# A change to a kernel

A Trainium2 kernel in raw Bass. Each change is traced through the code before it is run; then its result is given, and at the end why.

## The inputs

From the reference program:

~~~python
kernel_name = 'mk_perceiver_d1_seqx_r4_3e5853'
~~~

The reference program's inputs, by name, type and shape:

~~~text
x: float32 [16, 64, 256]
ctx_1024: float32 [16, 256, 256]
mask_BxS2_bk0: bool [16, 256]
L0_xattn_Wq: float32 [256, 256]
L0_xattn_Wkv: float32 [256, 512]
L0_xattn_Wproj: float32 [256, 256]
L0_xattn_bproj: float32 [256]
L0_attn_norm_w: float32 [256]
L0_attn_norm_b: float32 [256]
L0_attn_in_proj_w: float32 [1024, 256]
L0_attn_conv_w: float32 [512, 1, 4]
L0_attn_conv_b: float32 [512]
L0_attn_x_proj_w: float32 [33, 512]
L0_attn_dt_w: float32 [512, 1]
L0_attn_dt_b: float32 [512]
L0_attn_A_log: float32 [512, 16]
L0_attn_D_skip: float32 [512]
L0_attn_out_proj_w: float32 [256, 512]
L0_ffn_w_gate: float32 [1024, 256]
L0_ffn_w_up: float32 [1024, 256]
L0_ffn_w_down: float32 [256, 1024]
~~~

## The kernel

This version passes the check below. Parts that the changes do not touch are left out, as marked.

~~~python
from contextlib import ExitStack
import concourse.bass as bass
from concourse import mybir
ALU = mybir.AluOpType
ACT = mybir.ActivationFunctionType
AX = mybir.AxisListType.X
F32 = mybir.dt.float32
BF16 = mybir.dt.bfloat16
U8 = mybir.dt.uint8
P = 128
B, L, D = 16, 64, 256
LK = 256
H, HD = 16, 16
KD = D // P
NT = B * L // P
TK = 2 * LK
UNITS = 8
DI, DS, DC = 512, 16, 4
NC = DI // P
TG = 512
NG = B * L // TG
SG = TG // L
FI = 1024
NFI = FI // P
EPS = 1e-5
HUGE = 3.4028234663852886e38
QSCALE = HD ** -0.5
# ... lines 28 to 34 stand in the diff
NH, GT = 2, TG // P
HN = DS // NH
HU = 2 * HN * L
NHU = NG * NC * NH * GT
NSLOT = NG * NC * NH
RING_H, RING_X = 3, 5
LAG_ACC = 3
PE, ACTE, DVE, POOL, SP = "tensor", "scalar", "vector", "pool", "sync"
LAG_TURN, LAG_VALUES = 1, 2
LAG_INVERT, LAG_COPY_ODD, LAG_COPY_EVEN = 1, 3, 3
PE_KEYS0, PE_KEYS1, PE_QUERIES_IN, PE_QUERIES, PE_VALS0 = 0, 2, 2, 3, 4
PE_VALS1, PE_PROJECT, PE_SCAN_IN = 5, 3, 6
# ... lines 47 to 54 stand in the diff
        self.i, self.c, self.par = i, c, c % 2
        self.t = i * 2 + c
        self.half = i + c // 2
    def step(self, n):
        return Tile(self.i, self.c + n)
def build(nc, x, ctx_t, mask, wq, wkv, wproj, bproj, vecs, cons, win, wall, wout, wg, wu, wd, out):
    with ExitStack() as ctx:
        def sb(name, shape, dt=F32):
            return ctx.enter_context(nc.sbuf_tensor(name, shape, dt))
        from_one = {e: [] for e in (PE, ACTE, DVE, POOL, SP)}
        def sem(name, by=None):
            s = ctx.enter_context(nc.semaphore(name))
            if by is not None:
                from_one[by].append(s)
            return s
        con = sb("con", [P, NCON])
        vec = sb("vec", [P, NVEC])
        ident = con[:, CON_ID:CON_ID + P]
# ... lines 73 to 75 left out
        resid = sb("resid", [P, NT, D])
        xnt = sb("xnt", [P, KD, NT * P])
# ... lines 78 to 84 left out
        y1 = sb("y1", [P, D])
        z = sb("z", [P, D])
        xn3 = sb("xn3", [P, D])
        win_sb = sb("win_sb", [P, KD, 2 * DI])
        wall_sb = sb("wall_sb", [P, NC, P])
        wout_sb = sb("wout_sb", [P, NC, D])
# ... lines 91 to 98 left out
        xipad = sb("xipad", [P, 2, SG, L + DC - 1])
        yz = sb("yz", [P, 2, TG])
        bsb = yz[:, 1]
        o_even = yz[:, 0, 0:D].rearrange("p (g q) -> p g q", g=4)
        att = yz[:, 0, D:2 * D].rearrange("p (g q) -> p g q", g=4)
        btmp = sb("btmp", [P, TG])
        bc3 = sb("bc3", [P, TG], BF16)
        bc_hi2 = sb("bc_hi2", [P, TG], BF16)
        bt = sb("bt", [P, GT, NH, HN])
        wgq = sb("wgq", [P, KD, FI], BF16)
        wuq = sb("wuq", [P, KD, FI], BF16)
        wdq = sb("wdq", [P, NFI, D], BF16)
        wsum = sb("wsum", [P, 3])
        wmean = sb("wmean", [P, 3])
        winv = sb("winv", [P, 3])
# ... lines 114 to 120 stand in the diff
        ctx_sb = first_use(10240, 2048).rearrange("p (a k n) -> p a k n", a=2, k=KD)
        maskf = first_use(12288, 1024).rearrange("p (a n) -> p a n", a=2)
        pt_sb = first_use(13312, 2048).rearrange("p (u a q) -> p u a q", u=4, a=4)
        wraw = [first_use(15360 + 2048 * n, 2048) for n in range(3)]
        wkv_sb = first_use(21504, 1024).rearrange("p (k n) -> p k n", k=KD)
        wq_sb = first_use(22528, 512).rearrange("p (k n) -> p k n", k=KD)
# ... lines 127 to 133 stand in the diff
        cb = both[:, 8192:16384].rearrange("p (h t n) -> p h t n", h=NH, t=GT)
        bd = both[:, 16384:20480].rearrange("p (h t n) -> p h t n", h=NH, t=GT)
        h_sb = both[:, 20480:23552].rearrange("p (k n) -> p k n", k=RING_H)
        ut = both[:, 23552:25600].rearrange("p (i s d) -> p i s d", i=2, s=SG)
        f_h = [u_sb[:, k, 0:D] for k in range(2)]
        f_hi = [u_sb[:, k, D:2 * D] for k in range(2)]
        f_hqb = [btmp[:, P * k:P * (k + 1)].bitcast(BF16) for k in range(2)]
        f_hqtb = [btmp[:, P * (2 + k):P * (3 + k)].bitcast(BF16).rearrange("p (k t) -> p k t", k=KD)
                  for k in range(2)]
        f_s = [sb(f"f_s{k}", [P, 16]) for k in range(2)]
        f_sg = [xc[:, 2 * k:2 * k + 2].rearrange("p a t -> p (a t)") for k in range(2)]
# ... lines 145 to 154 left out
        def bank(k, n=1):
            return ps[:, 512 * k:512 * (k + n)]
        o_ps = bank(4)
        o_view = o_ps.rearrange("p (g r q) -> p g r q", g=4, r=2)
        loaded_kv, loaded_first = sem("loaded_kv"), sem("loaded_first")
        loaded_mask = sem("loaded_mask")
        loaded = sem("loaded")
        loaded2 = sem("loaded2")
        wraw_loaded = sem("wraw_loaded")
        ctx_loaded = [sem("ctx_loaded0"), sem("ctx_loaded1")]
        passed = sem("passed")
        consts = sem("consts")
        ln_stats = [sem(f"ln_stats{n}", DVE) for n in range(3)]
        ln_mv = [sem(f"ln_mv{n}", DVE) for n in range(3)]
        ln_ve = [sem(f"ln_ve{n}", POOL) for n in range(3)]
        ln_rstd = [sem(f"ln_rstd{n}", POOL) for n in range(3)]
# ... lines 171 to 182 stand in the diff
        expd = sem("expd", ACTE)
        rden_ready = sem("rden_ready", DVE)
        normed = sem("normed", POOL)
        pt_ready = sem("pt_ready", PE)
        pt_in_sb = [sem("pt_in_sb0", ACTE), sem("pt_in_sb1", DVE)]
        pv_done = sem("pv_done", PE)
        o_even_ready, att_ready = sem("o_even_ready", DVE), sem("att_ready", DVE)
        proj_ready, y1_ready = sem("proj_ready", PE), sem("y1_ready", DVE)
        resid_ready = sem("resid_ready", POOL)
        x3t_ready, xnt_ready = sem("x3t_ready", PE), sem("xnt_ready", ACTE)
        w_abs, w_sum, w_mean = sem("w_abs", ACTE), sem("w_sum"), sem("w_mean")
        w_inv, w_step = sem("w_inv"), sem("w_step")
        a_exp, a_ready = sem("a_exp"), sem("a_ready")
        inproj_ready, xi_sb, z_sb = sem("inproj_ready", PE), sem("xi_sb", DVE), sem("z_sb", ACTE)
        pad_zero, conv_step, xc_ready = sem("pad_zero"), sem("conv_step", DVE), sem("xc_ready", ACTE)
        z_silu = sem("z_silu", ACTE)
        pr_ready, bsb_ready, bc_step = sem("pr_ready", PE), sem("bsb_ready", ACTE), sem("bc_step", DVE)
        dt_ready, delta_ready = sem("dt_ready", PE), sem("delta_ready", ACTE)
        bt_ready, bt_sb, bd_ready = sem("bt_ready", PE), sem("bt_sb", DVE), sem("bd_ready", POOL)
        u_ready, ut_ready = sem("u_ready", DVE), sem("ut_ready", PE)
        ut_dve, ut_act = sem("ut_dve", DVE), sem("ut_act", ACTE)
        c_ready, c_dve, c_act = sem("c_ready", PE), sem("c_dve", DVE), sem("c_act", ACTE)
        da_zero, da_ready = sem("da_zero", POOL), sem("da_ready", ACTE)
        db_ready, h_ready = sem("db_ready", PE), sem("h_ready", DVE)
        g_ready, y_seed, y_acc = sem("g_ready", POOL), sem("y_seed", PE), sem("y_acc", PE)
        yz_ready, yzt_ready, yz_sb = sem("yz_ready", DVE), sem("yzt_ready", PE), sem("yz_sb", ACTE)
        outproj_ready, x2_ready = sem("outproj_ready", PE), sem("x2_ready", DVE)
        f_st, f_gu_ready = sem("f_st", DVE), sem("f_gu_ready", DVE)
        f_dve, f_pool, f_hq = sem("f_dve", DVE), sem("f_pool", POOL), sem("f_hq", DVE)
        f_hqt, f_hqt_sb = sem("f_hqt", PE), sem("f_hqt_sb", ACTE)
        f_gate, f_up, f_silu = sem("f_gate", PE), sem("f_up", PE), sem("f_silu", ACTE)
        f_dve2 = sem("f_dve2", DVE)
        f_gq, f_gqt, f_gqt_sb = sem("f_gq", DVE), sem("f_gqt", PE), sem("f_gqt_sb", ACTE)
        f_down, f_out = sem("f_down", PE), sem("f_out", DVE)
# ... lines 217 to 219 left out
        def count(n):
            return (max(n, 0) if isinstance(n, int) else n) + 1
# ... lines 222 to 224 left out
        def lagged(tile, u, lag, first, fn, only=None):
            v = u - lag
            if v >= UNITS or v < 0 and first:
                return
            if only is None or v % 2 == only:
                fn(tile if v >= 0 else tile.step(-1), v % UNITS)
# ... lines 231 to 257 left out
        def ffn_pe(pe, turn_gated, out_proj):
            tb = bank(6).bitcast(BF16)
            tb2 = bank(7).bitcast(BF16)
            def inputs(tile, first=False):
                k = tile.par
# ... lines 263 to 266 left out
                for j in range(KD):
# ... lines 268 to 273 left out
                for n in range(2):
                    for j in range(KD):
                        mm = pe.matmul(bank(4 + n), f_hqtb[k][:, j], wgq[:, j, n * 512:(n + 1) * 512],
                                       start=j == 0, stop=j == KD - 1)
                mm.then_inc(f_gate, 1)
# ... lines 279 to 281 left out
                for n in range(2):
                    for j in range(KD):
                        mm = pe.matmul(bank(n), f_hqtb[k][:, j], wuq[:, j, n * 512:(n + 1) * 512],
                                       start=j == 0, stop=j == KD - 1)
                mm.then_inc(f_up, 1)
            def activations(tile):
                k = tile.par
# ... lines 289 to 295 left out
                for j in range(NFI):
                    mm = pe.matmul(bank(2 + k)[:, 0:D], f_gqtb[k][:, j], wdq[:, j], start=j == 0, stop=j == NFI - 1)
                mm.then_inc(f_down, 1)
            def step(tile, before, nxt, after):
                if nxt:
# ... lines 301 to 315 left out
        def _(sp):
            start(sp, SP)
            sp.dma_start(wkv_sb[:], wkv.rearrange("(k p) n -> p k n", p=P)).then_inc(loaded_kv, 16)
            def load_ctx(tile):
                sp.wait_ge(v_ready[1], count(tile.t - 1))
                sp.dma_start(ctx_sb[:, tile.par], ctx_t[bass.ds(tile.t, 1)].rearrange("a p k n -> (a p) k n")
                             ).then_inc(ctx_loaded[tile.par], 16)
# ... lines 323 to 337 left out
                load_ctx(Tile(i, 0))
                load_ctx(Tile(i, 1))
            for i in range(NT // 2):
                for c in range(2):
                    tile = Tile(i, c)
                    sp.wait_ge(f_out, count(tile.t + 1))
                    sp.dma_start(out[bass.ds(tile.t, 1)].rearrange("a p d -> (a p) d"), f_o[c][:]
                                 ).then_inc(stored[c], 16)
            for c in range(2):
                sp.wait_ge(stored[c], count(16 * (NT // 2)))
        @block.tensor
# ... lines 349 to 366 stand in the diff
                for q in range(2):
                    for kt in range(2):
                        tr = pe.transpose(bank(2 + u % 2)[:, (q * 2 + kt) * P:(q * 2 + kt + 1) * P],
# ... lines 370 to 388 stand in the diff
                    pe.wait_ge(ctx_loaded[tile.par], tile.half * 16 + 16)
                    pe.wait_ge(v_in_sb[1], count(tile.t))
                else:
                    pe.wait_ge(v_in_sb[0], count(tile.t))
                for k in range(KD):
                    mm = pe.matmul(bank(6 - hf), wkv_sb[:, k, hf * P:(hf + 1) * P], ctx_sb[:, tile.par, k],
                                   start=k == 0, stop=k == KD - 1)
                mm.then_inc(k_ready[hf], 1)
            def queries_in(tile):
                pe.wait_ge(ln_out[0], count(tile.t + 1))
                pe.wait_ge(xnt_ready, count(tile.t * 2 - 4))
                for k in range(KD):
                    tr = pe.transpose(bank(7)[:, k * P:(k + 1) * P], xn1[:, k * P:(k + 1) * P], ident)
                tr.then_inc(x1t_ready, 1)
            def queries(tile):
                pe.wait_ge(x1t_sb, count(tile.t + 1))
                pe.wait_ge(k_sb[0], count(tile.t + 1))
                for hf in range(KD):
                    for k in range(KD):
                        mm = pe.matmul(bank(6)[:, hf * P:(hf + 1) * P], wq_sb[:, k, hf * P:(hf + 1) * P],
                                       xn1t[:, k], start=k == 0, stop=k == KD - 1)
                mm.then_inc(q_ready, 1)
            def vals(tile, bb):
# ... lines 412 to 418 stand in the diff
                                       ctx_sb[:, tile.par, k, bb * LK + kt * P:bb * LK + (kt + 1) * P],
                                       wkv_sb[:, k, D:2 * D], start=k == 0, stop=k == KD - 1)
                mm.then_inc(v_ready[bb], 1)
            def project(tile, more):
                pe.wait_ge(att_ready, count(tile.t + 1))
                if more:
                    pe.wait_ge(x1t_sb, count(tile.t + 3))
                for hf in range(KD):
                    mm = pe.matmul(bank(7)[:, 0:D], att[:, 2 * hf:2 * hf + 2].rearrange("p b q -> p (b q)"),
                                   wproj_sb[:, hf], start=hf == 0, stop=hf == KD - 1)
                mm.then_inc(proj_ready, 1)
            def scan_in(tile, b=7):
                pe.wait_ge(ln_out[2], count(tile.t + 1))
                for k in range(KD):
                    tr = pe.transpose(bank(b)[:, k * P:(k + 1) * P], xn3[:, k * P:(k + 1) * P], ident)
                tr.then_inc(x3t_ready, 1)
            def in_proj(g, m, k, free):
# ... lines 436 to 439 left out
                for j in range(KD):
                    if m < NC:
                        mm = pe.matmul(bank(k), win_sb[:, j, m * P:(m + 1) * P], xnt[:, j, g * TG:(g + 1) * TG],
                                       start=j == 0, stop=j == KD - 1)
                    else:
                        at = (g * GT + m - NC) * P
                        mm = pe.matmul(bank(k), xnt[:, j, at:at + P], win_sb[:, j, DI:2 * DI],
                                       start=j == 0, stop=j == KD - 1)
                mm.then_inc(inproj_ready, 1)
            def in_proj_early(m):
                if m < 2:
                    in_proj(0, m, 5 + m % 2, (v_in_sb[m], NT))
                elif m < NC + 2:
                    in_proj(0, m, 5 + m % 2, (xi_sb, m - 1))
                else:
                    in_proj(0, m, 5 + m % 2, (z_sb, m - NC - 1))
# ... lines 456 to 469 stand in the diff
                        if u == PE_KEYS1:
                            keys(nxt, 1)
                        if u == PE_QUERIES_IN:
                            if weights == "round":
                                pe.wait_ge(w_mean, 1)
                            queries_in(nxt)
                        if u == PE_QUERIES:
                            queries(nxt)
                        if u == PE_VALS0:
                            vals(nxt, 0)
                        if u == PE_VALS1:
                            vals(nxt, 1)
                    if u == PE_PROJECT and not first:
                        project(prev, not last)
# ... lines 484 to 486 left out
                    lagged(tile, u, LAG_VALUES, first, values, 1)
                    if last:
                        in_proj_early(u)
            pe.wait_ge(loaded_kv, 16)
            pe.wait_ge(consts, N_CONSTS)
            t0 = Tile(0, 0)
            keys(t0, 0)
            keys(t0, 1)
            pe.wait_ge(loaded_first, N_FIRST)
            queries_in(t0)
            queries(t0)
# ... lines 498 to 504 stand in the diff
            for u in range(UNITS, UNITS + LAG_TURN):
                lagged(t7, u, LAG_TURN, False, turn_probs)
            for u in range(UNITS, UNITS + LAG_VALUES):
                lagged(t7, u, LAG_VALUES, False, values, 1)
            def x_proj(g, c, k, free):
                pe.wait_ge(free[0], count(free[1]))
                pe.wait_ge(xc_ready, count(g * NC + c + 1))
                mm = pe.matmul(bank(k), wall_sb[:, c], xc[:, ring_x(g, c)], start=c == 0, stop=c == NC - 1)
                if c == NC - 1:
                    mm.then_inc(pr_ready, 1)
            def spread_dt(g, k, free):
# ... lines 516 to 518 left out
            def turn_b(g, k, free):
                pe.wait_ge(free[0], count(free[1]))
                pe.wait_ge(bsb_ready, count(g + 1))
                rows = ident[:, B_ROW:B_ROW + DS].rearrange("p (h r n) -> p h r n", h=NH, r=2)
                for s in range(SG):
                    for r in range(2):
                        out_v = bank(k)[L * r:L * (r + 1), 0:GT * DS].rearrange("p (t h s n) -> p t h s n", t=GT, h=NH, s=2)
                        mm = pe.matmul(out_v[:, s // 2, :, s % 2], bsb[:, s * L:(s + 1) * L], rows[:, :, r],
                                       start=True, stop=True)
                mm.then_inc(bt_ready, 1)
            def spread_c(g, nh, tt, q, k, free):
                pe.wait_ge(free[0], count(free[1]))
                for i in range(4):
                    mm = pe.matmul(bank(k)[:, i * P:(i + 1) * P], sel[:, nh * HN + q * 4 + i],
                                   bc3[:, tt * P:(tt + 1) * P], start=True, stop=True)
                mm.then_inc(c_ready, 1)
            def turn_u(i, half, k, free):
                pe.wait_ge(free[0], count(free[1]))
                pe.wait_ge(u_ready, count(i + 1))
                for s in range(4):
                    at = (half * 4 + s) * L
                    for r in range(2):
                        mm = pe.matmul(bank(k)[L * r:L * (r + 1), s * P:(s + 1) * P],
                                       u_sb[:, i % 2, at:at + L], ident, start=True, stop=True)
                mm.then_inc(ut_ready, 1)
            def seed(i):
                if i == 0:
                    pe.wait_ge(att_ready, count(NT))
                elif i == 1:
# ... lines 548 to 552 left out
                for tt in range(GT):
                    mm = pe.matmul(bank(4 + i % 2)[:, tt * P:(tt + 1) * P],
                                   xc[:, i % RING_X, tt * P:(tt + 1) * P], diagd[:, i % NC],
                                   start=tt == 0, stop=False, skip_group_check=True)
                mm.then_inc(y_seed, 1)
            def inflow(hu):
                e = Half(hu)
                if hu < 2:
                    pe.wait_ge(masked, count(NT * 16))
# ... lines 562 to 569 left out
                for s in range(2):
                    for r in range(2):
                        out_v = bank(2 * (hu % 2) + r).rearrange("p (n s t) -> p n s t", s=2, t=L)
                        mm = pe.matmul(out_v[:, :, s], ut[L * r:L * (r + 1), e.idx % 2, 2 * e.tt + s],
                                       bd[L * r:L * (r + 1), e.nh, e.tt, s * HN // 2 * L:(s + 1) * HN // 2 * L],
                                       start=True, stop=True, skip_group_check=True)
                mm.then_inc(db_ready, 1)
            def accumulate(hu):
                e = Half(hu)
                pe.wait_ge(g_ready, count(hu + 1))
                for n in range(HN):
                    mm = pe.matmul(bank(4 + e.idx % 2)[:, e.tt * P:(e.tt + 1) * P], h_sb[:, hu % RING_H, n * P:(n + 1) * P], ident, start=False,
                                   stop=e.nh == NH - 1 and n == HN - 1, is_transpose=True, skip_group_check=True)
                mm.then_inc(y_acc, 1)
# ... lines 584 to 589 left out
            def out_proj(g, half, k, free):
                pe.wait_ge(free[0], count(free[1]))
                for tt in (2 * half, 2 * half + 1):
                    pe.wait_ge(yz_sb, count(g * GT + tt + 1))
                    for c in range(NC):
                        mm = pe.matmul(bank(k)[:, tt % 2 * D:(tt % 2 + 1) * D], yz[:, tt % 2, c * P:(c + 1) * P],
                                       wout_sb[:, c], start=c == 0, stop=c == NC - 1)
                    mm.then_inc(outproj_ready, 1)
# ... lines 598 to 703 left out
        def _(act):
            start(act, ACTE)
            act.dma_start(con[:], cons).then_inc(loaded_first, 16)
            act.dma_start(resid[:, 0], x[0:P]).then_inc(loaded_first, 16)
            act.dma_start(wq_sb[:], wq.rearrange("(k p) n -> p k n", p=P)).then_inc(loaded_first, 16)
            def copy_keys(tile):
                act.wait_ge(k_ready[0], count(tile.t + 1))
                act.wait_ge(s_ready, count(tile.t * 8 - 8))
                act.activation(kt_sb[:, tile.par, 0], bank(6), ACT.Copy).then_inc(k_sb[0], 1)
            def copy_vals(tile):
                act.wait_ge(v_ready[0], count(tile.t + 1))
                act.wait_ge(pv_done, count(tile.t * 4 - 4))
                act.activation(v_sb[:, tile.par, 0].rearrange("p k d -> p (k d)"), bank(5), ACT.Copy
                               ).then_inc(v_in_sb[0], 1)
            def copy_x1t(tile):
                act.wait_ge(x1t_ready, count(tile.t + 1))
                act.wait_ge(q_ready, count(tile.t))
                act.activation(xn1t[:].rearrange("p k t -> p (k t)"), bank(7)[:, 0:D], ACT.Copy).then_inc(x1t_sb, 1)
            def exps(tile, u):
                act.wait_ge(masked, count(tile.t * 16 + (2 * u + 2)))
                act.wait_ge(rden_ready, count(tile.t * 8 + (u - 3)))
                for q in range(2):
                    s = sm[:, u % 4, q * LK:(q + 1) * LK]
                    act.activation(s, s, ACT.Exp, scale=-1.0, bias=negmax[:, u % 4, q:q + 1],
                                   accum_out=den[:, u % 4, q:q + 1]).then_inc(expd, 1)
            def copy_pt(tile, u):
                act.wait_ge(pt_ready, count(tile.t * 8 + (u + 1)))
                act.wait_ge(pv_done, count(tile.t * 4 + (u // 2 - 1)))
                act.activation(pt_sb[:, u % 4].rearrange("p a q -> p (a q)"), bank(2), ACT.Copy
                               ).then_inc(pt_in_sb[0], 1)
            def copy_xnt(tile, b=7):
                act.wait_ge(x3t_ready, count(tile.t + 1))
                for k in range(KD):
# ... lines 737 to 739 left out
            def body(tile, first, last, weights):
                nxt, prev = tile.step(1), tile.step(-1)
                for u in range(UNITS):
                    exps(tile, u)
                    lagged(tile, u, LAG_COPY_EVEN, first, copy_pt, 0)
                    if not last:
                        if u == ACT_KEYS:
                            copy_keys(nxt)
                        if u == ACT_X1T:
                            copy_x1t(nxt)
                        if u == ACT_VALS:
                            copy_vals(nxt)
                    if weights == "sum" and u in (1, 3, 5):
                        sum_weights(u // 2)
                    if weights == "round" and u == UNITS - 1:
                        make_a()
                    if last:
# ... lines 757 to 772 left out
            t0 = Tile(0, 0)
            copy_keys(t0)
            copy_x1t(t0)
            copy_vals(t0)
# ... lines 777 to 797 left out
            def decay(sl, n):
# ... lines 799 to 806 left out
                act.activation(da[sl % 2].rearrange("p (a n s t) -> p a n s t", a=GT, n=HN, s=2)[:, :, n, :, 1:L],
                               delta[:, idx % RING_X].rearrange("p (a s t) -> p a s t", a=GT, s=2)[:, :, :, 1:L],
# ... lines 809 to 833 left out
            for u in range(UNITS, UNITS + LAG_COPY_EVEN):
# ... lines 835 to 909 left out
            def inputs(tile):
                k = tile.par
                act.wait_ge(f_hqt, count(tile.t + 1))
                act.wait_ge(f_up, count(tile.t - 1))
                act.activation(f_hqtb[k].rearrange("p k t -> p (k t)"), bank(6).bitcast(BF16)[:, 0:D], ACT.Copy
# ... lines 915 to 918 left out
            def step(tile, before, nxt, after):
                if nxt:
# ... lines 921 to 923 left out
                act.activation(f_gqtb[tile.par].rearrange("p k t -> p (k t)"), bank(7).bitcast(BF16)[:, 0:FI],
# ... lines 925 to 933 left out
        def _(dve):
            start(dve, DVE)
# ... lines 936 to 949 left out
            def ln_second(n, tile, src, dst):
                dve.wait_ge(ln_rstd[n], count(tile.t + 1))
                dve.tensor_scalar(dst, src, meanvar[n][:, 0:1], rstd[n][:, 0:1], ALU.subtract, ALU.mult
                                  ).then_inc(ln_out[n], 1)
            def x_of(tile):
                return resid[:, bass.ds(tile.t, 1)].rearrange("p a d -> p (a d)")
            def ln1_second(tile):
                dve.wait_ge(x1t_ready, count(tile.t))
                ln_second(0, tile, x_of(tile), xn1[:])
            def copy_keys(tile):
                dve.wait_ge(k_ready[1], count(tile.t + 1))
                dve.wait_ge(s_ready, count(tile.t * 8 - 8))
# ... lines 962 to 970 stand in the diff
                dve.tensor_copy(v_sb[:, tile.par, 1].rearrange("p k d -> p (k d)"), bank(6)).then_inc(v_in_sb[1], 1)
            def make_mask(tile):
                dve.wait_ge(masked, count(tile.t * 16 - 16))
# ... lines 974 to 980 stand in the diff
                dve.wait_ge(pt_ready, count(tile.t * 8 + (u - 3)))
# ... lines 982 to 988 stand in the diff
                dve.wait_ge(normed, count(tile.t * 16 + (2 * u - 6)))
                dve.reciprocal(rden[:, u % 4], den[:, u % 4]).then_inc(rden_ready, 1)
            def copy_pt(tile, u):
                dve.wait_ge(pt_ready, count(tile.t * 8 + (u + 1)))
                dve.wait_ge(pv_done, count(tile.t * 4 + (u // 2 - 1)))
                dve.tensor_copy(pt_sb[:, u % 4].rearrange("p a q -> p (a q)"), bank(3)).then_inc(pt_in_sb[1], 1)
            def pick_heads(tile):
                dve.wait_ge(pv_done, count(tile.t * 4 + 4))
                dve.wait_ge(att_ready, count(tile.t))
                dve.tensor_scalar(o_even[:], o_view[:, :, 0], con[:, CON_PAR:CON_PAR + 1], None, ALU.mult
                                  ).then_inc(o_even_ready, 1)
                dve.wait_ge(o_even_ready, count(tile.t + 1))
                dve.wait_ge(proj_ready, count(tile.t))
                dve.scalar_tensor_tensor(att[:], o_view[:, :, 1], con[:, CON_PAR + 1:CON_PAR + 2], o_even[:],
                                         ALU.mult, ALU.add).then_inc(att_ready, 1)
            def add_proj(tile):
# ... lines 1005 to 1007 left out
                dve.tensor_tensor(y1[:], bank(7)[:, 0:D], x_of(tile), ALU.add).then_inc(y1_ready, 1)
# ... lines 1009 to 1016 left out
            def body(tile, first, last, weights):
                nxt, prev = tile.step(1), tile.step(-1)
                for u in range(UNITS):
# ... lines 1020 to 1022 left out
                    if not last:
                        if u == DVE_LN1_FIRST:
                            ln_first(0, nxt, x_of(nxt), None, 0)
                        if u == DVE_LN1_SECOND:
                            ln1_second(nxt)
                        if u == DVE_KEYS:
                            copy_keys(nxt)
                        if u == DVE_QUERIES:
                            copy_queries(nxt)
                        if u == DVE_VALS:
                            copy_vals(nxt)
                        if u == DVE_MASK:
                            make_mask(nxt)
# ... lines 1036 to 1042 left out
                    if last:
                        if u == 0:
                            dve.memset(xipad[:, :, :, 0:DC - 1], 0.0).then_inc(pad_zero, 1)
                            round_weights(UNITS - 1, 9)
# ... lines 1047 to 1054 left out
                    if weights == "round":
                        if u == 0:
                            dve.wait_ge(w_sum, 1)
                            dve.tensor_scalar(wmean[:], bank(7)[:, 0:3], 1.0 / (D * FI), EPS, ALU.mult, ALU.max
# ... lines 1059 to 1066 left out
            def round_weights(a, b):
                for j in range(a, b):
# ... lines 1069 to 1071 left out
                    if j < 3:
                        dve.tensor_scalar(wraw[n], wraw[n], winv[:, n:n + 1], MAGIC, ALU.mult, ALU.add
                                          ).then_inc(w_step, 1)
                    elif j < 6:
# ... lines 1076 to 1078 left out
            def late_constants():
                dve.tensor_copy(identb[:], ident).then_inc(consts, 1)
                dve.tensor_copy(sel[:], con[:, CON_SEL:CON_SEL + NSEL].unsqueeze(2).broadcast_to([P, NSEL, P])
                                ).then_inc(consts, 1)
                for c in range(NC):
                    dve.tensor_scalar(diagd[:, c], ident, vec[:, VEC_D + c:VEC_D + c + 1], None, ALU.mult
# ... lines 1085 to 1091 left out
            def convolve(g, c):
# ... lines 1093 to 1097 left out
                for tap in range(DC):
                    src = xipad[:, c % 2, :, tap:tap + L]
                    w = vec[:, VEC_CONVW + c * DC + tap:VEC_CONVW + c * DC + tap + 1]
                    if tap == 0:
                        dve.tensor_scalar(acc, src, w, vec[:, VEC_CONVB + c:VEC_CONVB + c + 1], ALU.mult,
                                          ALU.add).then_inc(conv_step, 1)
                    else:
                        dve.wait_ge(conv_step, count((g * NC + c) * DC + tap))
                        dve.scalar_tensor_tensor(acc, src, w, acc, ALU.mult, ALU.add).then_inc(conv_step, 1)
            t0 = Tile(0, 0)
            dve.wait_ge(consts, N_CONSTS)
            ln_first(0, t0, x_of(t0), None, 0)
            ln1_second(t0)
            copy_keys(t0)
            copy_queries(t0)
            dve.wait_ge(loaded_mask, 16)
            make_mask(t0)
            copy_vals(t0)
# ... lines 1116 to 1118 left out
            for u in range(UNITS, UNITS + max(LAG_INVERT, LAG_COPY_ODD)):
                lagged(t7, u, LAG_INVERT, False, invert_sums)
                lagged(t7, u, LAG_COPY_ODD, False, copy_pt, 1)
            def scan(hu):
                e = Half(hu)
                if hu == 0:
                    dve.wait_ge(v_ready[1], count(NT))
                    dve.wait_ge(q_ready, count(NT))
# ... lines 1127 to 1130 left out
                dve.tensor_tensor_scan(h_sb[:, hu % RING_H], da[e.slot % 2][:, e.tt * HU:(e.tt + 1) * HU],
                                       bank(2 * (hu % 2), 2), 0.0, ALU.mult, ALU.add).then_inc(h_ready, 1)
            def gate(i):
# ... lines 1134 to 1137 left out
                dve.tensor_tensor(gates, bank(4 + i % 2).rearrange("p (t d) -> p t d", t=GT), gates, ALU.mult
# ... lines 1139 to 1159 left out
            def u_of(g, c):
# ... lines 1161 to 1163 left out
                dve.tensor_tensor(u_sb[:, c % 2], delta[:, ring_x(g, c)], xc[:, ring_x(g, c)], ALU.mult
# ... lines 1165 to 1173 left out
            def add_scan(g, half):
                dve.wait_ge(resid_ready, count(NT))
                for tt in (2 * half, 2 * half + 1):
                    r = resid[:, g * GT + tt]
                    dve.wait_ge(outproj_ready, count(g * GT + 2 * half + 2))
                    dve.tensor_tensor(r, bank((6 if half else 7) if g == 0 else (7 if half else 6))
                                      [:, tt % 2 * D:(tt % 2 + 1) * D], r, ALU.add).then_inc(x2_ready, 1)
            def ffn_statistics(tile):
                s = f_s[tile.par]
# ... lines 1183 to 1187 left out
            def inputs(tile):
                k, s = tile.par, f_s[tile.par]
# ... lines 1190 to 1194 left out
                dve.tensor_scalar(f_h[k], x_of(tile), col(C_MV), col(C_RS), ALU.subtract, ALU.mult).then_inc(f_dve, 1)
# ... lines 1196 to 1198 left out
                dve.tensor_scalar(col(C_CL), col(C_M), EPS, 1.0 / 127.0, ALU.max, ALU.mult).then_inc(f_dve, 1)
# ... lines 1200 to 1202 left out
                dve.tensor_scalar(col(C_SG, 2), wmean[:, 0:2], col(C_CL), None, ALU.mult).then_inc(f_dve, 1)
                dve.wait_ge(f_dve, count(done(5)))
                dve.tensor_scalar(f_hi[k], f_h[k], col(C_INV), MAGIC, ALU.mult, ALU.add).then_inc(f_dve, 1)
# ... lines 1206 to 1208 left out
            def output(tile):
                k = tile.par
                dve.wait_ge(f_down, count(tile.t + 1))
                dve.wait_ge(stored[k], count(tile.half * 16))
                dve.scalar_tensor_tensor(f_o[k][:], bank(2 + k)[:, 0:D], f_s2[k][:, 3:4], x_of(tile), ALU.mult, ALU.add
                                         ).then_inc(f_out, 1)
            def step(tile, before, nxt, after):
                k, s, s2 = tile.par, f_s[tile.par], f_s2[tile.par]
                def done(j):
                    return tile.t * N_FD2 + j
                if nxt:
# ... lines 1220 to 1222 left out
                dve.scalar_tensor_tensor(f_gu[k], bank(0, 2), s[:, C_SU:C_SU + 1], f_sg[k], ALU.mult, ALU.mult
# ... lines 1224 to 1231 left out
                dve.tensor_scalar(s2[:, 1:2], s2[:, 0:1], EPS, 1.0 / 127.0, ALU.max, ALU.mult).then_inc(f_dve2, 1)
                dve.wait_ge(f_dve2, count(done(2)))
                dve.reciprocal(s2[:, 2:3], s2[:, 1:2]).then_inc(f_dve2, 1)
                dve.wait_ge(f_out, count(tile.t - 1))
                dve.tensor_tensor(s2[:, 3:4], s2[:, 1:2], wmean[:, 2:3], ALU.mult).then_inc(f_dve2, 1)
                dve.wait_ge(f_dve2, count(done(4)))
                dve.tensor_scalar(f_gi[k], f_gu[k], s2[:, 2:3], MAGIC, ALU.mult, ALU.add).then_inc(f_dve2, 1)
                dve.wait_ge(f_dve2, count(done(5)))
                dve.wait_ge(f_gqt, count(tile.t - 1))
                dve.tensor_scalar(f_gqb[k], f_gi[k], MAGIC, 127.0, ALU.subtract, ALU.min).then_inc(f_gq, 1)
            pick_heads(t7)
            split(0)
            add_proj(t7)
            dve.wait_ge(pv_done, count(NT * 4))
# ... lines 1246 to 1252 stand in the diff
            copy_ut(0, 0, 5)
            copy_c(0, 1, 6)
            for hu in range(NHU):
                scan(hu)
                if hu == 0:
                    copy_ut(0, 1, 5)
                if hu in (0, 1, 2):
                    copy_c(hu + 1, 0, 7)
                    copy_c(hu + 1, 1, 6)
                if hu == 0:
                    u_of(0, 1)
# ... lines 1264 to 1321 left out
        @block.gpsimd
        def _(pool):
            start(pool, POOL)
            def rstds(n, tile):
                pool.wait_ge(ln_mv[n], count(tile.t + 1))
                pool.tensor_tensor(vareps[n][:], meanvar[n][:, 1:2], eps[:], ALU.add).then_inc(ln_ve[n], 1)
                pool.wait_ge(ln_ve[n], count(tile.t + 1))
                pool.wait_ge(ln_out[n], count(tile.t))
                pool.tensor_tensor(rstd[n][:], vareps[n][:], neg_half[:], ALU.pow).then_inc(ln_rstd[n], 1)
            def x_of(tile):
                return resid[:, bass.ds(tile.t, 1)].rearrange("p a d -> p (a d)")
# ... lines 1333 to 1347 stand in the diff
                for q in range(2):
                    s = sm[:, u % 4, q * LK:(q + 1) * LK]
                    pool.tensor_scalar(s, s, rden[:, u % 4, q:q + 1], 1.0, ALU.mult, ALU.mult).then_inc(normed, 1)
            def body(tile, first, last, weights):
                nxt, prev = tile.step(1), tile.step(-1)
                for u in range(UNITS):
                    if u == POOL_RSTD0 and not last:
                        rstds(0, nxt)
                    if u == POOL_BIAS and not last:
                        add_bias(nxt)
                    if u == POOL_RSTD1 and not first:
                        rstds(1, prev)
                    if u == POOL_RSTD2 and not first:
# ... lines 1361 to 1370 stand in the diff
            pool.wait_ge(consts, N_CONSTS)
# ... lines 1372 to 1378 stand in the diff
            t7 = Tile(0, NT - 1)
            def spread_b(g, nh, tt):
                pool.wait_ge(bt_sb, count(g + 1))
                if g:
                    pool.wait_ge(db_ready, count((NC - 1) * NH * GT + nh * GT + tt + 1))
                pool.tensor_tensor(
                    bd[:, nh, tt].rearrange("p (n t) -> p n t", n=HN),
                    con[:, CON_M64:CON_M64 + L].unsqueeze(1).broadcast_to([P, HN, L]),
                    bt[:, tt, nh].unsqueeze(2).broadcast_to([P, HN, L]),
                    ALU.mult).then_inc(bd_ready, 1)
            def weigh(hu):
# ... lines 1390 to 1393 left out
                elif e.nh:
# ... lines 1395 to 1398 left out
                pool.tensor_tensor(h, h, cb[:, e.nh, e.tt], ALU.mult).then_inc(g_ready, 1)
            def ffn_rstd(tile):
                s = f_s[tile.par]
                pool.wait_ge(f_st, count(tile.t * 2 + 2))
                pool.tensor_tensor(s[:, C_VE:C_VE + 1], s[:, C_MV + 1:C_MV + 2], eps[:], ALU.add).then_inc(f_pool, 1)
                pool.wait_ge(f_pool, count(tile.t * 2 + 1))
                pool.tensor_tensor(s[:, C_RS:C_RS + 1], s[:, C_VE:C_VE + 1], neg_half[:], ALU.pow).then_inc(f_pool, 1)
            pool.wait_ge(s_ready, count(NT * 8))
            pool.wait_ge(pt_ready, count(NT * 8))
            pool.wait_ge(w_step, 9)
            for k in range(2):
                pool.memset(da[k].rearrange("p (s t) -> p s t", t=L)[:, :, 0:1], 0.0).then_inc(da_zero, 1)
# ... lines 1411 to 1425 left out
            def step(tile, before, nxt, after):
# ... lines 1427 to 1429 left out
def kernel(**inputs):
    import numpy as np
    import concourse.bacc as bacc
    from concourse.bass_utils import run_bass_kernel_spmd
    a = {k: np.asarray(v) for k, v in inputs.items()}
    def per_partition(v):
        v = v.reshape(v.shape[0] // P, P, *v.shape[1:])
        return np.moveaxis(v, 0, 1)
    def rows(v):
        return per_partition(v).reshape(P, -1)
    x_proj = a["L0_attn_x_proj_w"]
    wall = np.zeros((DI, P), np.float32)
    for k in range(3):
        wall[:, 32 * k:32 * k + DS] = x_proj[1 + DS:].T
        wall[:, 32 * k + DS] = x_proj[0]
    wall[:, B_ROW:B_ROW + DS] = x_proj[1:1 + DS].T
# ... lines 1446 to 1452 stand in the diff
    ], axis=1).astype(np.float32)
    arrays = {
        "x": a["x"].reshape(B * L, D),
        "ctx_t": a["ctx_1024"].reshape(NT, TK, KD, P).transpose(0, 3, 2, 1),
        "mask": np.broadcast_to(a["mask_BxS2_bk0"].reshape(1, B * LK), (P, B * LK)),
        "wq": a["L0_xattn_Wq"],
        "wkv": a["L0_xattn_Wkv"],
        "wproj": a["L0_xattn_Wproj"],
        "bproj": np.broadcast_to(a["L0_xattn_bproj"][None], (P, D)),
        "vecs": np.concatenate([
            rows(a["L0_attn_conv_w"].reshape(DI, DC)), rows(a["L0_attn_conv_b"]), rows(a["L0_attn_dt_w"]),
            rows(a["L0_attn_dt_b"]), rows(a["L0_attn_D_skip"]), rows(a["L0_attn_A_log"]),
            rows(a["L0_attn_norm_w"]), rows(a["L0_attn_norm_b"])], axis=1),
# ... lines 1466 to 1469 left out
        "wg": rows(a["L0_ffn_w_gate"].T),
        "wu": rows(a["L0_ffn_w_up"].T),
        "wd": rows(a["L0_ffn_w_down"].T),
    }
    arrays = {k: np.ascontiguousarray(v) for k, v in arrays.items()}
# ... lines 1475 to 1477 left out
    args.append(nc.dram_tensor("out", (NT, P, D), F32, kind="ExternalOutput").ap())
    build(nc, *args)
    r = run_bass_kernel_spmd(nc, [{f"in_{k}": v for k, v in arrays.items()}], core_ids=[0])
    return r.results[0]["out"].reshape(B, L, D)
~~~

## The check

Each version is built for the chip and then run in the instruction-level simulator with its race detector on. The run must end, and the outputs must be finite and agree with the reference within bounds. A version can fail by a data race, a semaphore race, a deadlock, NaN or inf, wrong values, a read of memory that it has not written, or a refusal by the build. The simulator fills memory that was never written with NaN and refuses most reads of bytes that still belong to an earlier tile.

## Change 1, to the kernel above

~~~diff
--- before.py
+++ after.py
@@ -28,7 +28,7 @@
 MAGIC = 12582912.0
 VEC_CONVW, VEC_CONVB, VEC_DTW, VEC_DTB, VEC_D, VEC_ALOG, VEC_NW, VEC_NB = 0, 16, 20, 24, 28, 32, 96, 98
 NVEC = 100
-CON_ID, CON_HEAD, CON_PAR, CON_SEL, CON_M64 = 0, 128, 136, 138, 155
+CON_ID, CON_PAR, CON_SEL, CON_M64 = 0, 128, 130, 147
 NSEL = DS + 1
 NCON = CON_M64 + L
 B_ROW = 96
@@ -47,8 +47,7 @@
 ACT_KEYS, ACT_X1T, ACT_VALS, ACT_XNT = 3, 3, 5, 7
 DVE_LN1_FIRST, DVE_LN1_SECOND, DVE_KEYS, DVE_QUERIES, DVE_VALS = 0, 2, 5, 5, 7
 DVE_MASK, DVE_PICK_HEADS, DVE_ADD_PROJ, DVE_NORM_Y1, DVE_NORM_Z = 5, 4, 5, 6, 7
-POOL_RSTD0, POOL_BIAS, POOL_RSTD1, POOL_RSTD2, POOL_SPREAD0 = 2, 3, 4, 6, 3
-POOL_SPREAD1 = 5
+POOL_RSTD0, POOL_BIAS, POOL_RSTD1, POOL_RSTD2 = 2, 3, 4, 6
 COPY_INNER_AT, CONVOLVE_AT = (2, 4, 5, 7), (3, 4, 5, 7)
 class Tile:
     def __init__(self, i, c):
@@ -114,7 +113,7 @@
         both = sb("both", [P, 25600])
         def first_use(at, n):
             return both[:, at:at + n]
-        qbd = first_use(0, 4096).rearrange("p (a b k n) -> p a b k n", a=2, b=2, k=KD)
+        q2 = first_use(0, 1024).rearrange("p (a k b r q) -> p a k b r q", a=2, k=KD, b=2, r=2)
         sm = first_use(4096, 2048).rearrange("p (a n) -> p a n", a=4)
         kt_sb = first_use(6144, 2048).rearrange("p (a k n) -> p a k n", a=2, k=KD)
         v_sb = first_use(8192, 2048).rearrange("p (a b k d) -> p a b k d", a=2, b=2, k=2)
@@ -127,7 +126,6 @@
         mask_sb = first_use(23040, 1024).bitcast(U8)
         xn1 = first_use(24064, 256)
         xn1t = first_use(24320, 256).rearrange("p (k t) -> p k t", k=KD)
-        qt = first_use(24576, 256).rearrange("p (k t) -> p k t", k=KD)
         wproj_sb = first_use(24832, 512).rearrange("p (k n) -> p k n", k=KD)
         bproj_sb = first_use(25344, 256)
         da = [both[:, 4096 * k:4096 * (k + 1)] for k in range(2)]
@@ -171,12 +169,11 @@
         ln_out = [sem(f"ln_out{n}", DVE) for n in range(3)]
         xb_ready = sem("xb_ready", POOL)
         x1t_ready, x1t_sb = sem("x1t_ready", PE), sem("x1t_sb", ACTE)
-        q_ready, q_sb = sem("q_ready", PE), sem("q_sb", DVE)
+        q_ready, q2_ready = sem("q_ready", PE), sem("q2_ready", DVE)
         k_ready = [sem("k_ready0", PE), sem("k_ready1", PE)]
         k_sb = [sem("k_sb0", ACTE), sem("k_sb1", DVE)]
         v_ready = [sem("v_ready0", PE), sem("v_ready1", PE)]
         v_in_sb = [sem("v_in_sb0", ACTE), sem("v_in_sb1", DVE)]
-        qbd_ready = sem("qbd_ready", POOL)
         maskf_ready = sem("maskf_ready", DVE)
         s_ready = sem("s_ready", PE)
         masked = sem("masked", DVE)
@@ -349,18 +346,20 @@
         def _(pe):
             start(pe, PE)
             def scores(tile, u):
-                bb, hf, jj = u // 4, (u // 2) % 2, u % 2
+                hf = u // 4
                 if u == 0:
-                    pe.wait_ge(qbd_ready, count(tile.t * 2 + 2))
-                    pe.wait_ge(k_sb[0], count(tile.t + 1))
-                if u == 2:
-                    pe.wait_ge(k_sb[1], count(tile.t + 1))
-                pe.wait_ge(masked, count(tile.t * 16 + (2 * u - 2)))
-                for q in range(2):
-                    j = 2 * jj + q
-                    mm = pe.matmul(bank(u % 2)[:, q * LK:(q + 1) * LK], qbd[:, tile.par, bb, hf, j * P:(j + 1) * P],
-                                   kt_sb[:, tile.par, hf, bb * LK:(bb + 1) * LK], start=True, stop=True)
-                mm.then_inc(s_ready, 1)
+                    pe.wait_ge(q2_ready, count(tile.t * 2 + 2))
+                if u % 4 == 0:
+                    pe.wait_ge(k_sb[hf], count(tile.t + 1))
+                pe.wait_ge(masked, count(tile.t * 16 + 2 * u))
+                for bb in range(2):
+                    for v in (u, u + 1):
+                        rows = slice(32 * (v % 4), 32 * (v % 4) + 32)
+                        mm = pe.matmul(bank(v % 2)[:, bb * LK:(bb + 1) * LK],
+                                       q2[rows, tile.par, hf, bb].rearrange("p r q -> p (r q)"),
+                                       kt_sb[rows, tile.par, hf, bb * LK:(bb + 1) * LK], start=True, stop=True)
+                        if bb == 1:
+                            mm.then_inc(s_ready, 1)
             def turn_probs(tile, u):
                 pe.wait_ge(normed, count(tile.t * 16 + (2 * u + 2)))
                 pe.wait_ge(pt_in_sb[u % 2], count(tile.t * 4 + u // 2))
@@ -370,19 +369,20 @@
                                           sm[:, u % 4, q * LK + kt * P:q * LK + (kt + 1) * P], ident)
                 tr.then_inc(pt_ready, 1)
             def values(tile, u):
-                bb, hf = u // 4, (u // 2) % 2
+                hf = u // 4
                 if u == 1:
                     pe.wait_ge(v_in_sb[0], count(tile.t + 1))
+                    pe.wait_ge(v_in_sb[1], count(tile.t + 1))
                     pe.wait_ge(att_ready, count(tile.t))
-                if u == 5:
-                    pe.wait_ge(v_in_sb[1], count(tile.t + 1))
                 pe.wait_ge(pt_in_sb[0], count(tile.t * 4 + (u // 2 + 1)))
                 pe.wait_ge(pt_in_sb[1], count(tile.t * 4 + (u // 2 + 1)))
-                for kt in range(2):
-                    for j in range(4):
-                        mm = pe.matmul(o_ps[32 * j:32 * j + 32, (hf * 2 + bb) * P:(hf * 2 + bb + 1) * P],
-                                       v_sb[:, tile.par, bb, kt, hf * P + 32 * j:hf * P + 32 * j + 32],
-                                       pt_sb[:, u % 4 - 1 + j // 2, j % 2 * 2 + kt], start=kt == 0, stop=kt == 1)
+                for bb in range(2):
+                    for kt in range(2):
+                        for v in (u - 1, u):
+                            j = v % 4
+                            mm = pe.matmul(o_ps[32 * j:32 * j + 32, (hf * 2 + bb) * P:(hf * 2 + bb + 1) * P],
+                                           v_sb[:, tile.par, bb, kt, hf * P + 32 * j:hf * P + 32 * j + 32],
+                                           pt_sb[:, v % 4, bb * 2 + kt], start=kt == 0, stop=kt == 1)
                 mm.then_inc(pv_done, 1)
             def keys(tile, hf):
                 if hf == 0:
@@ -412,7 +412,7 @@
                 if bb == 0:
                     pe.wait_ge(k_sb[1], count(tile.t + 1))
                 else:
-                    pe.wait_ge(q_sb, count(tile.t + 1))
+                    pe.wait_ge(q2_ready, count(tile.t * 2 + 2))
                 for kt in range(2):
                     for k in range(KD):
                         mm = pe.matmul(bank(5 + bb)[:, kt * D:(kt + 1) * D],
@@ -456,14 +456,14 @@
             def body(tile, first, last, weights):
                 nxt, prev = tile.step(1), tile.step(-1)
                 for u in range(UNITS):
-                    if u < UNITS - 2:
-                        scores(tile, u + 2)
-                    elif not last:
-                        scores(nxt, u + 2 - UNITS)
                     if weights == "round" and u == 0:
                         pe.wait_ge(w_abs, count(3))
                         pe.wait_ge(xnt_ready, count(2 * (NT - 3)))
                         pe.matmul(bank(7)[:, 0:3], ones[:], wsum[:], start=True, stop=True).then_inc(w_sum, 1)
+                    if u % 2 == 0 and u < UNITS - 2:
+                        scores(tile, u + 2)
+                    elif u % 2 == 0 and not last:
+                        scores(nxt, 0)
                     if not last:
                         if u == PE_KEYS0:
                             keys(nxt, 0)
@@ -498,7 +498,6 @@
             vals(t0, 0)
             vals(t0, 1)
             scores(t0, 0)
-            scores(t0, 1)
             pe.wait_ge(loaded, N_LOADED)
             over_tiles(pe, body)
             t7 = Tile(0, NT - 1)
@@ -962,9 +961,11 @@
                 dve.tensor_copy(kt_sb[:, tile.par, 1], bank(5)).then_inc(k_sb[1], 1)
             def copy_queries(tile):
                 dve.wait_ge(q_ready, count(tile.t + 1))
-                dve.wait_ge(qbd_ready, count(tile.t * 2))
-                dve.tensor_scalar(qt[:].rearrange("p k t -> p (k t)"), bank(6)[:, 0:D], -QSCALE, None, ALU.mult
-                                  ).then_inc(q_sb, 1)
+                dve.wait_ge(s_ready, count(tile.t * 8 - 8))
+                for r in range(2):
+                    dve.tensor_scalar(q2[:, tile.par, :, :, r], bank(6)[:, 0:D].rearrange("p (k b q) -> p k b q", k=KD, b=2),
+                                      con[:, CON_PAR + r:CON_PAR + r + 1], -QSCALE, ALU.mult, ALU.mult
+                                      ).then_inc(q2_ready, 1)
             def copy_vals(tile):
                 dve.wait_ge(v_ready[1], count(tile.t + 1))
                 dve.wait_ge(pv_done, count(tile.t * 4 - 4))
@@ -974,7 +975,6 @@
                 dve.tensor_scalar(maskf[:, tile.par], mask_sb[:, bass.ds(tile.t * TK, TK)], HUGE, None, ALU.mult
                                   ).then_inc(maskf_ready, 1)
             def mask_scores(tile, u):
-                bb = u // 4
                 dve.wait_ge(s_ready, count(tile.t * 8 + (u + 1)))
                 if u == 0:
                     dve.wait_ge(maskf_ready, count(tile.t + 1))
@@ -982,7 +982,7 @@
                 dve.sem_inc(passed, 1)
                 for q in range(2):
                     dve.tensor_tensor_reduce(sm[:, u % 4, q * LK:(q + 1) * LK], bank(u % 2)[:, q * LK:(q + 1) * LK],
-                                             maskf[:, tile.par, bb * LK:(bb + 1) * LK], 1.0, HUGE, ALU.add,
+                                             maskf[:, tile.par, q * LK:(q + 1) * LK], 1.0, HUGE, ALU.add,
                                              ALU.min, negmax[:, u % 4, q:q + 1]).then_inc(masked, 1)
             def invert_sums(tile, u):
                 dve.wait_ge(expd, count(tile.t * 16 + (2 * u + 2)))
@@ -1246,7 +1246,6 @@
             dve.wait_ge(v_ready[1], count(NT))
             dve.wait_ge(q_ready, count(NT))
             dve.wait_ge(proj_ready, count(NT))
-            dve.wait_ge(qbd_ready, count(NT * 2))
             copy_b(0, 3)
             u_of(0, 0)
             copy_c(0, 0, 7)
@@ -1333,15 +1332,6 @@
             def add_bias(tile):
                 pool.wait_ge(ln_out[0], count(tile.t + 1))
                 pool.tensor_tensor(x_of(tile), x_of(tile), bproj_sb[:], ALU.add).then_inc(xb_ready, 1)
-            def spread_queries(tile, halves):
-                pool.wait_ge(q_sb, count(tile.t + 1))
-                pool.wait_ge(s_ready, count(tile.t * 8 - 8))
-                for hf in halves:
-                    pool.tensor_tensor(
-                        qbd[:, tile.par, :, hf].rearrange("p b (h q) -> p b h q", h=8),
-                        qt[:, hf].rearrange("p (b q) -> p b q", b=2).unsqueeze(2).broadcast_to([P, 2, 8, L]),
-                        con[:, CON_HEAD:CON_HEAD + 8].unsqueeze(1).unsqueeze(3).broadcast_to([P, 2, 8, L]),
-                        ALU.mult).then_inc(qbd_ready, 1)
             def normalise(tile, u):
                 pool.wait_ge(rden_ready, count(tile.t * 8 + (u + 1)))
                 pool.sem_inc(passed, 1)
@@ -1361,10 +1351,6 @@
                         rstds(2, prev)
                         pool_resid(prev)
                     normalise(tile, u)
-                    if u == POOL_SPREAD0 and not last:
-                        spread_queries(nxt, [0])
-                    if u == POOL_SPREAD1 and not last:
-                        spread_queries(nxt, [1])
             def pool_resid(tile):
                 pool.wait_ge(ln_out[1], count(tile.t + 1))
                 pool.tensor_tensor(x_of(tile), y1[:], z[:], ALU.add).then_inc(resid_ready, 1)
@@ -1372,7 +1358,6 @@
             pool.wait_ge(loaded_first, N_FIRST)
             t0 = Tile(0, 0)
             rstds(0, t0)
-            spread_queries(t0, range(KD))
             pool.wait_ge(loaded, N_LOADED)
             add_bias(t0)
             over_tiles(pool, body)
@@ -1446,7 +1431,6 @@
     head = np.arange(P)
     cons = np.concatenate([
         np.eye(P),
-        head[:, None] // HD == np.arange(8)[None],
         head[:, None] // HD % 2 == np.arange(2)[None],
         (head[:, None] % 32 == np.arange(NSEL)[None]) & (head[:, None] < B_ROW),
         head[:, None] % L == np.arange(L)[None],
~~~

### Trace

1. Hunks in order.
 - Constants: `CON_HEAD` goes; PAR=128, SEL=130, M64=147. The POOL_SPREAD slots go.
 - `qbd` (4096 columns) becomes `q2` (1024 columns at both[0]). `qt` goes.
 - Semaphores: `q_sb` and `qbd_ready` go; `q2_ready` (DVE) comes.
 - `scores` does two units per call on banks 0 and 1, with K=32 row slices. `values` is re-indexed over bb, kt, v (bank 4). `vals(…,1)` waits on `q2_ready`.
 - PE body: the `w_sum` matmul moves ahead of scores, and scores is called at even u only. Prologue: one scores call.
 - DVE: `copy_queries` writes `q2`; the mask index becomes q; a tail wait goes. Pool loses `spread_queries`. The host array loses 8 columns.

2. Constant layout. Columns are eye 128, parity 2, NSEL 17, L 64, so offsets are 0, 128, 130, 147 and NCON is 211. These match the concatenation.

3. `q2` shape. a·k·b·r·q = 2·2·2·2·64 = 1024. `q2[:, par, :, :, r]` is [P,2,2,64], and bank 6 viewed as (k b q) is the same shape. `queries` puts half hf at column hf·128 with tokens as (b, q), so the values land correctly. The scalars are a [P,1] fp32 pointer and an immediate, the form `wraw` already uses with `winv` and MAGIC. The PSUM source and SBUF destination are legal for VectorE.

4. Is `con` loaded when DVE first reads it in `copy_queries(t0)`? DVE waits `q_ready` count(1). PE issues the queries matmuls after `pe.wait_ge(loaded_first, N_FIRST)`, and con's DMA increments that semaphore. The order is transitive and holds.

5. Arithmetic of scores. For v, rows 32·(v%4) hold heads 2(v%4) and 2(v%4)+1 of half v//4. The r=0 copy keeps dims where p//16 is even, and r=1 the odd ones. The product over 32 rows is therefore the single head's dot product, for output partitions (r, q). Columns bb·256 hold batch bb's keys. `mask_scores` now uses maskf column block q, which is bb. That agrees.

6. Arithmetic of values. `turn_probs` writes block q·2+kt with q=bb, and values reads `pt_sb[:, v % 4, bb * 2 + kt]`. Output rows are 32j, columns (hf·2+bb)·128 with (r q) inside, as `o_view` and the parity picks expect. At u=5: hf=1, v=4,5, j=0,1, slots 0,1. At u=7: j=2,3, slots 2,3. Every (hf, bb, j) is written once per tile.

7. Do the interleaved groups in bank 4 clear each other's bits? The Trainium skill's PSUM page says a first matmul clears bank × written quadrants. The two open groups use different quadrants j. For one j, kt=0 and kt=1 of bb=0 finish before bb=1 starts. No partial sum is lost.

8. Row tiles sharing a bank. The same page warns that two row tiles must not write one bank at once. In scores(0) the sequence is v0 to bank 0, v1 to bank 1, v0 to bank 0, v1 to bank 1, so each bank sees one row tile. scores(2) uses tiles 2 and 3 on those banks only after `masked` reaches count(16t+4), which follows the s_ready increments of v=0,1. Row start 96 is among the permitted 0/32/64/96 starts on the tensor-engine page. Output is 256 fp32 columns, within a bank.

9. Bank reuse by DVE. Unit u increments `s_ready` on its bb=1 matmul, v before v+1, so s_ready at 8t+u+1 means unit u is whole; matmuls complete in program order per the skill. DVE may read bank 0 while PE finishes bank 1: different banks. Waiting masked 16t+2u means masks through u−1 are done, which frees both banks. For nxt u=0 this is 16(t+1), the whole previous tile.

10. Could the stronger `masked` wait deadlock? PE body u (even) now waits for mask u+1, at DVE body u+1, so DVE body u must not need PE body u.
 - u=0: DVE waits `w_sum` in the round body. The matmul now stands before scores on PE, and its own waits (w_abs 3, xnt_ready from earlier tiles) come from earlier bodies.
 - u=2: `ln1_second(nxt)` waits x1t_ready of the previous transpose. Mask 3 needs pt_ready 8t.
 - u=4: `pick_heads(prev)` needs pv_done from PE body 1; project in PE body 3 needs att from DVE body 4, whose mask 4 needs scores(4,5) from PE body 2. Mask 5 needs turn 1, PE body 2. `copy_pt(1)` needs turn 1.
 - u=6: DVE body 5 needs keys (PE 2), queries (PE 3) and proj (PE 3). Body 6 needs turn 3 (PE 4) and rstds(1) from Pool body 4, which needs only DVE 5. Mask 7 needs turn 3.
 No cycle appears.

11. Last tile. `COPY_INNER_AT` puts copies at DVE 2, 4, 5, 7, fed by in_proj_early at PE 0, 1, 2, 3. scores(4) at PE 2 needs DVE body 2, fed by PE 0; scores(6) at PE 4 needs DVE body 4, fed by PE 1. ACT's last-tile lines are left out, so its part cannot be followed.

12. Slot reuse. `copy_queries(nxt)` waits s_ready count(8·nxt−8): all scores of tile nxt−2, which had the same parity. q2_ready gains 2 per tile, and both waits ask for 2t+2. `vals(…,1)` overwrites bank 6 only after both copies have read it. In the prologue, DVE reaches copy_queries before any mask, so vals(t0,1) and scores(t0,0) proceed.

13. v_sb. values at u=1 now waits both `v_in_sb`, and the DVE copy stands in body 7 of the previous tile while this runs in PE body 3. Overwrites wait pv_done 4t−4, four increments per tile as before.

14. Waits removed with qbd. Pool's q_sb and s_ready waits served only the spread. The DVE tail wait covered `qt`, now gone, and incidentally Pool's read of `bproj_sb`, which `ut` overlays. That read feeds x_of(t7), which `add_proj(t7)` reads on DVE before; the wait there is in lines left out, but the data dependency needs it. q2 lies under da[0]; Pool's memset waits s_ready count(NT·8), after all PE reads.

15. Every index and counter traced closes. The riskiest access is the pair of row-tiled matmuls into banks 0 and 1, closed by `pe.wait_ge(masked, count(tile.t * 16 + 2 * u))`, with the moved `w_sum` matmul closing the tightest ordering loop. The remaining doubt is hidden last-tile ACT code. The forecast is that the version passes.

Verdict before the run: it passes the check (chance of passing: 88 in 100).

### Result

The version passed the check. It also gave the right result on a Trainium2 chip.

## Why change 1 passed

A near version deadlocked:

~~~text
DeadlockException: Deadlock detected!
simulate(): machine quiescent with 23 timeline(s) still parked — deadlock:
  Core 0: DVE waits for PE, PE waits for DVE.
  Core 0: DVE is stuck at I-4930 (TensorScalarPtr, kernel.py:1058): w_sum (Sem156) is 0 and must be >= 1. PE I-1040 (Matmult, kernel.py:466) would add 1, but comes 5 instructions after I-1034, where PE is stuck.
  Core 0: PE is stuck at I-1034 (Matmult, kernel.py:358): masked (Sem140) is 99 and must be >= 101. DVE I-6862 (ISA, kernel.py:984) would add 1, but comes 5 instructions after I-4930, where DVE is stuck; 29 more instructions would add to it.
[cut]
~~~

From that version to this one:

~~~diff
--- before.py
+++ after.py
@@ -457,12 +457,12 @@
                 nxt, prev = tile.step(1), tile.step(-1)
                 for u in range(UNITS):
+                    if weights == "round" and u == 0:
+                        pe.wait_ge(w_abs, count(3))
+                        pe.wait_ge(xnt_ready, count(2 * (NT - 3)))
+                        pe.matmul(bank(7)[:, 0:3], ones[:], wsum[:], start=True, stop=True).then_inc(w_sum, 1)
                     if u % 2 == 0 and u < UNITS - 2:
                         scores(tile, u + 2)
                     elif u % 2 == 0 and not last:
                         scores(nxt, 0)
-                    if weights == "round" and u == 0:
-                        pe.wait_ge(w_abs, count(3))
-                        pe.wait_ge(xnt_ready, count(2 * (NT - 3)))
-                        pe.matmul(bank(7)[:, 0:3], ones[:], wsum[:], start=True, stop=True).then_inc(w_sum, 1)
                     if not last:
                         if u == PE_KEYS0:
~~~

The tightest place is the start of the `weights == "round"` body. `scores(tile, 2)` now issues units 2 and 3 together, so its `pe.wait_ge(masked, count(tile.t * 16 + 2 * u))` needs the masks of units 0 and 1. DVE masks unit 0, then stops in the same body at `dve.wait_ge(w_sum, 1)`, before unit 1's mask. PE must therefore issue the `wsum` matmul before `scores`, and this version does.

In the near version the matmul stood after `scores`. For tile 6 the wait is 6·16 + 4, plus 1 from `count`, which is 101. The message has `masked` at 99, which is 96 + 2 + 1: only unit 0 of that tile is masked. PE is stuck there, DVE is stuck at `w_sum` 0, and each needed increment lies behind the other's wait.

The kernel before the change also had the matmul after `scores`, but its wait was `2 * u - 2`. At u = 2 that asks for unit 0's mask only, already given before DVE reached `w_sum`.

The deciding rule is that each engine's stream issues in order and a wait holds everything behind it. The printed code and the message show it. The right result on the chip was reported for this version; the near version on the chip is not run.

The trace in hindsight. The forecast was right. Step 10 decided it: it asked whether the stronger `masked` wait could close a loop, and found that the `w_sum` matmul "now stands before scores on PE". Recounted: NCON 211, `q2` 1024 columns, the mask wait 16t + 2u, and pt_ready 8t, 8t + 2 and 8t + 4 for masks 3, 5 and 7 all hold.

Step 10's claim that `w_abs` comes from earlier bodies, step 11 on the last tile and step 14's wait in `add_proj` rested on left-out lines. The pass shows no deadlock or reported race there in the simulator, and the chip run gave the right result.

To carry over. When a change issues two units per call and so makes a producer wait for a later consumer step, check every other wait the consumer meets before that step, and check that the increment it needs is issued ahead of the strengthened wait.
